# A change to a kernel

A Trainium2 kernel in raw Bass. Each change is traced through the code before it is run; then its result is given, and at the end why.

## The inputs

The reference program's inputs, by name, type and shape:

~~~text
x: float32 [2, 128, 512]
ctx_1024: float32 [2, 2048, 512]
L0_xattn_q_w: float32 [512, 512]
L0_xattn_q_b: float32 [512]
L0_xattn_k_w: float32 [512, 512]
L0_xattn_k_b: float32 [512]
L0_xattn_v_w: float32 [512, 512]
L0_xattn_v_b: float32 [512]
L0_xattn_o_w: float32 [512, 512]
L0_xattn_o_b: float32 [512]
L0_attn_Wq: float32 [512, 512]
L0_attn_Wk: float32 [512, 512]
L0_attn_Wv: float32 [512, 512]
L0_attn_Wbeta: float32 [512, 32]
L0_attn_bbeta: float32 [32]
L0_attn_Wo: float32 [512, 512]
L0_attn_bo: float32 [512]
L0_attn_ln_gamma: float32 [512]
L0_attn_ln_beta: float32 [512]
L0_ffn_gate_w: float32 [8, 512]
L0_ffn_gate_b: float32 [8]
L0_ffn_w1: float32 [8, 512, 1024]
L0_ffn_b1: float32 [8, 1024]
L0_ffn_w2: float32 [8, 1024, 512]
L0_ffn_b2: float32 [8, 512]
~~~

## The kernel

This version passes the check below. Parts that the changes do not touch are left out, as marked.

~~~python
from contextlib import ExitStack
import concourse.bass as bass
from concourse import mybir
F32 = mybir.dt.float32
BF16 = mybir.dt.bfloat16
F32R = mybir.dt.float32r
I32 = mybir.dt.int32
U32 = mybir.dt.uint32
ALU = mybir.AluOpType
ACT = mybir.ActivationFunctionType
AX = mybir.AxisListType
P = 128
NB = 2
D = 512
DC = D // P
H, HD = 16, 32
G = P // HD
WINDOW = 64
C = 2
E, FF = 8, 1024
FC = FF // P
RING = 3
SLOTS = P
# ... lines 24 to 26 left out
def build(nc, x, ctx_t, rope, wk, wv, wq, wo, aq, ak, av, ao, wbeta, bbeta, biases, norm_rows,
          gate_w, gate_b, w1, b1, w2, b2, out):
    with ExitStack() as ctx:
# ... lines 30 to 32 left out
        def sem(name):
            if name not in sems:
                sems[name] = ctx.enter_context(nc.semaphore(name))
            return sems[name]
        bank = [ctx.enter_context(nc.psum_tensor(f"bank{i}", [P, D], F32)) for i in range(8)]
# ... lines 38 to 44 left out
        wbeta_s = sb("wbeta_s", [P, DC, H * C])
        bbeta_s = sb("bbeta_s", [H * C, 1])
# ... lines 47 to 56 left out
        row_pick = sb("row_pick", [3 * H * C, H * C], BF16)
        iota8 = sb("iota8", [P, E])
        slot_no = sb("slot_no", [P, SLOTS])
        before = sb("before", [P, P], BF16)
# ... lines 61 to 65 left out
        veps = sb("veps", [P, 4, NB])
# ... lines 67 to 70 left out
        negmax = sb("negmax", [P, NB, G, DC])
        beta_e = sb("beta_e", [H * C, NB, P])
        beta_r = sb("beta_r", [H * C, NB, P])
        beta_p = sb("beta_p", [3 * H * C, NB, P], BF16)
# ... lines 75 to 83 left out
        gatepT = sb("gatepT", [E, NB, P])
# ... lines 85 to 95 left out
        vv = sb_early("vv", [P, NB, H, HD])
        row_sum = sb_early("row_sum", [P, NB, D])
        prob_sum = sb_early("prob_sum", [P, NB, G, DC])
        bias_s = sb_early("bias_s", [5, D])
        bias_part = sb_early("bias_part", [3 * HD, D], BF16)
        probs = [w[:, 0:4 * D].rearrange("p (j c k) -> p j c k", j=G, c=DC) for w in wide]
        probsT = [w[:, 4 * D:8 * D].rearrange("p (j c k) -> p j c k", j=G, c=DC) for w in wide]
        decay = [w[:, :].rearrange("p (h e t) -> p h e t", h=H, e=C) for w in wide]
        mixedT = qT
        acc = x_s
# ... lines 106 to 120 left out
        spreadT = sb("spreadT", [P, 3, NB * P], F32R)
# ... lines 122 to 128 left out
        y_hi = sb("y_hi", [P, D], F32R)
        y_lo = sb("y_lo", [P, D], F32R)
        g_rest = sb("g_rest", [P, NB, E])
        block = ctx.enter_context(nc.Block())
        def norms(n, b):
            return NB * n + b + 1 if n < 2 else 2 * NB + 2 * b + n - 1
        def normed(n, b):
            return NB * min(n, 2) + b + 1
        def heads(ap):
            return ap.rearrange("p (h d) -> p h d", h=H)
        @block.sync
        def _(sp):
# ... lines 141 to 161 left out
            def experts(turn):
                for e in range(E):
# ... lines 164 to 167 left out
                    elif n == 1:
                        sp.wait_ge(sem("out_psum2"), NB)
                    elif n == 2:
                        sp.wait_ge(sem("mixed2"), DC * NB)
                        sp.wait_ge(sem("x2_step"), 2 * NB)
                    elif n >= RING:
# ... lines 174 to 182 left out
            for b in range(NB):
                sp.wait_ge(sem("result"), b + 1)
                sp.dma_start(out[:, b, :], acc[:, b, :]).then_inc(sem("stored"), 16)
            sp.wait_ge(sem("stored"), 16 * NB)
        @block.gpsimd
        def _(pool):
# ... lines 189 to 191 left out
            for g in range(3):
# ... lines 193 to 196 left out
                rows = row_pick[g * H * C:(g + 1) * H * C, :]
                pool.affine_select(out=rows, in_=rows, compare_op=ALU.not_equal, fill=1.0, base=0,
                                   pattern=[[-1, H * C]], channel_multiplier=1).then_inc(sem("row_set"), 1)
            pool.wait_ge(sem("row_set"), 3)
            pool.affine_select(out=ident[:, :], in_=ident[:, :], compare_op=ALU.not_equal, fill=1.0, base=0,
                               pattern=[[-1, P]], channel_multiplier=1).then_inc(sem("ident_set"), 1)
            pool.memset(half_neg[:, :], -0.5).then_inc(sem("cleared"), 1)
            pool.memset(ident_h[:, :], 0.0).then_inc(sem("cleared"), 1)
            pool.memset(eye4[:, :, :], 0.0).then_inc(sem("cleared"), 1)
            pool.memset(ones_h[:, :], 1.0).then_inc(sem("ones_set"), 1)
            pool.memset(ones_row[:, :], 1.0).then_inc(sem("ones_set"), 1)
            pool.memset(ones_f[:, :], 1.0).then_inc(sem("ones_set"), 1)
            pool.memset(zero_h[:, :], 0.0).then_inc(sem("ones_set"), 1)
# ... lines 210 to 215 stand in the diff
                    sem("veps"), 1)
                pool.wait_ge(sem("veps"), norms(n, b))
                pool.tensor_tensor(rstd[:, n, b:b + 1], veps[:, n, b:b + 1], half_neg[:, 0:1], ALU.pow).then_inc(
                    sem("rstd"), 1)
            root(0, 0)
            root(0, 1)
            pool.wait_ge(sem("band_clear"), 1)
            pool.wait_ge(sem("array_awake"), 1)
# ... lines 224 to 227 left out
                               pattern=[[0, DC], [1, P]], channel_multiplier=-1).then_inc(sem("band_set"), 1)
            pool.affine_select(out=eye4[:, :, :], in_=eye4[:, :, :], compare_op=ALU.not_equal, fill=1.0, base=0,
                               pattern=[[0, 4], [-1, P]], channel_multiplier=1).then_inc(sem("eye_set"), 1)
            pool.iota(iota8[:, :], pattern=[[1, E]], base=0, channel_multiplier=0,
                      allow_small_or_imprecise_dtypes=True).then_inc(sem("iota_set"), 1)
            pool.iota(slot_no[:, :], pattern=[[1, SLOTS]], base=FIRST_SLOT, channel_multiplier=0,
                      allow_small_or_imprecise_dtypes=True).then_inc(sem("iota_set"), 1)
# ... lines 235 to 252 stand in the diff
                pool.wait_ge(sem("x_hi"), b + 1)
                pool.tensor_tensor(x_lo[:, b, :], xn[:, b, :], x_hi[:, b, :].bitcast(F32), ALU.subtract).then_inc(
                    sem("x_lo"), 1)
        @block.scalar
        def _(act):
            def load(name, dst, src):
                act.dma_start(dst, src).then_inc(sem(name), 16)
            load("rope_in", rope_s[:, :, :], rope)
            def split_bias():
                act.wait_ge(sem("bias_in"), 16)
                act.wait_ge(sem("bias_clear"), 1)
                for k in range(3):
                    if k:
                        act.wait_ge(sem("bias_rest"), k)
                    act.activation(bias_part[HD * k:HD * k + 5, :], bias_s[:, :], ACT.Copy).then_inc(
                        sem("bias_part"), 1)
            def transposed(name, b, i, dst):
                act.wait_ge(sem(name + "_psum"), b + 1)
                act.activation(dst[:, :, b, :], bank[4 * b + i][:, :].rearrange("p (c t) -> p c t", c=DC),
                               ACT.Copy).then_inc(sem(name + "_sb"), 1)
            def values(name, b, i, n):
                act.wait_ge(sem(name + "_psum"), n)
                act.activation(vv[:, b, :, :], heads(bank[i][:, :]), ACT.Copy).then_inc(sem(name + "_sb"), 1)
# ... lines 276 to 282 left out
            def exps(b, js):
                for j in js:
                    n = b * G + j
# ... lines 286 to 290 left out
            def probs_transposed(b):
                for j in range(G):
                    act.wait_ge(sem("probT_psum"), b * G + j + 1)
                    act.activation(probsT[b][:, j].rearrange("p c k -> p (c k)"), bank[4 * b + j][:, :],
                                   ACT.Copy).then_inc(sem("probT_sb"), 1)
            def beta_exp(b):
                act.wait_ge(sem("beta_logit"), b + 1)
                act.activation(beta_e[:, b, :], beta_r[:, b, :], ACT.Exp, scale=-1.0).then_inc(sem("beta_exp"), 1)
            def row_sums(b):
                act.wait_ge(sem("sums_psum"), b + 1)
                for half in range(2):
                    cols = slice(half * 2 * P, (half + 1) * 2 * P)
                    act.activation(row_sum[:, b, cols], bank[4 * b + 1][:, cols], ACT.Copy, bias=DEN_EPS).then_inc(
                        sem("row_sum"), 1)
# ... lines 305 to 307 left out
            def row_high(b):
                act.wait_ge(sem("xn"), normed(3, b))
                act.activation(x_hi[:, b, :], xn[:, b, :], ACT.Copy).then_inc(sem("x_hi"), 1)
# ... lines 311 to 316 left out
            exps(0, range(G))
# ... lines 318 to 320 left out
            exps(1, range(G))
# ... lines 322 to 331 left out
            feature("q2T", 1, 0, qT)
            feature("k2T", 1, 1, kT)
            row_sums(1)
            row_high(0)
            transposed("x2nT", 0, 3, tT)
            row_high(1)
            gate_exp(0)
            transposed("x2nT", 1, 3, tT)
# ... lines 340 to 347 stand in the diff
                act.wait_ge(sem("back_psum"), n + 1)
                act.activation(slot_gate[:, n % 3:n % 3 + 1], bank[3][:, D - 1:D], ACT.Copy)
                act.activation(spreadT[:, n % 3, :], bank[3][:, 0:NB * P // 2].bitcast(BF16), ACT.Copy).then_inc(
                    sem("spreadT_sb"), 1)
            def experts(turn):
                for e in range(E):
                    n = turn * E + e
                    s = n % RING
# ... lines 356 to 358 left out
                    for half in range(2):
                        if n >= 1:
                            act.wait_ge(sem(("w2_used", "y_psum")[half]), n)
                        rows = slice(4 * half, 4 * half + 4)
                        act.activation(w2_hi[:, rows, :], w2_s[s][:, rows, :], ACT.Copy).then_inc(sem("w2_hi"), 1)
                    for half in range(2):
                        act.wait_ge(sem("hid_psum"), 2 * n + half + 1)
                        rows = slice(4 * half, 4 * half + 4)
                        for m in range(4 * half, 4 * half + 4):
                            ins = act.activation(hid[:, m, :], bank[half][:, (m % 4) * P:(m % 4 + 1) * P], ACT.Relu,
                                                 bias=b1_s[:, e, m:m + 1])
                        ins.then_inc(sem("hid_sb"), 1)
                        act.wait_ge(sem("hid_sb"), 2 * n + half + 1)
                        act.activation(hid_hi[:, rows, :], hid[:, rows, :], ACT.Copy).then_inc(sem("hid_hi"), 1)
                    if turn == 0 and e < E - 1 or turn == 1 and e < E - 1:
                        gathered(n + 1)
                    act.wait_ge(sem("y_psum"), n + 1)
                    if n >= 1:
# ... lines 377 to 382 stand in the diff
            with act.If(act.value_load(overflow[0:1, 0:1], min_val=0, max_val=1) > 0):
                gathered(E)
                experts(1)
        @block.tensor
        def _(pe):
            def project(name, b, i, lhs, w, ready, bias=None, between=None, inputs=None):
                o = bank[4 * b + i][:, :]
                if bias is not None:
                    add_bias(b, i, bias, start=True)
                for c in range(DC):
# ... lines 393 to 396 left out
                    mm = pe.matmul(o, lhs(c, b), w[:, c, :], start=(bias is None and c == 0), stop=(c == DC - 1))
                    if c == DC - 1:
                        mm.then_inc(sem(name), 1)
# ... lines 400 to 406 left out
            def turn(name, b, i, src):
                for c in range(DC):
                    mm = pe.transpose(bank[4 * b + i][:, c * P:(c + 1) * P], src[:, b, c * P:(c + 1) * P],
                                      ident[:, :])
                mm.then_inc(sem(name + "_psum"), 1)
            def keep_clock(i, n, after=None):
                if after is not None:
                    pe.wait_ge(sem(after[0]), after[1])
                for _ in range(n):
                    pe.matmul(bank[i][:, :], ident_h[:, :], band[:, :, :].rearrange("p c k -> p (c k)"),
                              start=True, stop=True, skip_group_check=True)
# ... lines 418 to 434 left out
            def values(b):
# ... lines 436 to 441 left out
                for c in range(DC):
                    mm = pe.matmul(bank[i][:, :], from_ctx(c, b), wv_s[:, c, :], start=False, stop=(c == DC - 1))
                mm.then_inc(sem("v_psum"), 1)
# ... lines 445 to 457 left out
            def mask(b, j):
                if b == 1 and j % 2 == 1:
                    pe.wait_ge(sem("v_sb"), (j + 1) // 2)
                elif j != 1:
                    pe.wait_ge(sem(("qT_sb", None, "q_rope", "kT_sb")[j]), b + 1)
                pe.matmul(bank[4 * b + j][:, :], ident_h[:, :], band[:, :, :].rearrange("p c k -> p (c k)"),
                          start=True, stop=False, skip_group_check=True)
            def scores(b, js):
                if js[0] == 0:
                    mask(b, 0)
                for c in range(DC):
                    for j in js:
                        mm = pe.matmul(bank[4 * b + j][:, c * P:(c + 1) * P], head(qT, j, c, b), head(kT, j, c, b),
                                       start=False, stop=(c == DC - 1), skip_group_check=True)
                        if c == DC - 1:
                            mm.then_inc(sem("score_psum"), 1)
            def probs_turned(b, js, fill=2):
                for j in js:
                    keep_clock(4 * b + j, fill, ("exp", b * G + j + 1))
                    pe.wait_ge(sem("prob"), b * G + j + 1)
                    for c in range(DC):
                        mm = pe.transpose(bank[4 * b + j][:, c * P:(c + 1) * P], probs[b][:, j, c, :], ident[:, :])
                    mm.then_inc(sem("probT_psum"), 1)
            def mix(b, name, ready, weights, rows=None):
                if rows is None:
                    pe.wait_ge(sem(ready), b * G + G)
                else:
                    for j in range(G):
                        pe.wait_ge(sem(ready), b * G + max(j + 1, 2))
                        mm = pe.matmul(bank[4 * b + 1][HD * j:HD * (j + 1), :], ones_f[:, :], rows(j),
                                       start=True, stop=True, skip_group_check=True)
                    mm.then_inc(sem("sums_psum"), 1)
                for c in range(DC):
                    for j in range(G):
                        mm = pe.matmul(bank[4 * b][HD * j:HD * (j + 1), c * P:(c + 1) * P], vv[:, b, G * c + j, :],
                                       weights(j, c), start=True, stop=True, skip_group_check=True)
                mm.then_inc(sem("pv" + name + "_psum"), 1)
# ... lines 495 to 501 left out
            def beta_logits(b):
                pe.wait_ge(sem("wbeta_in"), 16)
                pe.wait_ge(sem("x1nT_sb"), b + 1)
                for c in range(DC):
                    mm = pe.matmul(bank[4 * b][0:H * C, 0:P], wbeta_s[:, c, :], tT[:, c, b, :],
                                   start=(c == 0), stop=(c == DC - 1))
                mm.then_inc(sem("beta_psum"), 1)
            def spread(b, i):
                n = b * H // 2 + i
                o = bank[4 * b + 3 * (i % 2)]
                if i == 0:
                    pe.wait_ge(sem("beta_parts"), 3 * (b + 1))
                elif i == 1:
# ... lines 515 to 517 left out
                for k in range(2 * C):
                    mm = pe.matmul(o[:, k * P:(k + 1) * P],
                                   row_pick[:, 2 * C * i + k:2 * C * i + k + 1].to_broadcast((3 * H * C, P)),
                                   beta_p[:, b, :], start=True, stop=True, skip_group_check=True)
                mm.then_inc(sem("spread_psum"), 1)
            def spreads(b, steps):
                def between(c):
                    for i in steps.get(c, ()):
# ... lines 526 to 529 left out
            def keys2(b, of=0, steps={}):
                project("k2_psum", b, 2, from_tT, ak_s, "ak_in", between=spreads(of, steps))
            def values2(b, of=0, steps={}):
                project("v2_psum", b, 3, from_tT, av_s, "av_in", between=spreads(of, steps))
            def queries2_turned(b):
                pe.wait_ge(sem("q2_rope"), b + 1)
                pe.wait_ge(sem("decay_scan"), (b + 1) * H // 2)
# ... lines 537 to 540 left out
            def align(b):
                pe.wait_ge(sem("v2_sb"), b + 1)
                pe.wait_ge(sem("q2T_sb"), b + 1)
                pe.wait_ge(sem("k2T_sb"), b + 1)
                for c, j in [(c, j) for js in ((0, 1), (2, 3)) for c in range(DC) for j in js]:
                    mm = pe.matmul(bank[4 * b + j][:, c * P:(c + 1) * P], head(kT, j, c, b), head(qT, j, c, b),
                                   start=True, stop=True, skip_group_check=True)
                    if c == DC - 1:
                        mm.then_inc(sem("align_psum"), 1)
            def mix2(b):
                mix(b, "2", "gated", lambda j, c: decay[b][:, G * c + j, 0, :],
# ... lines 552 to 558 stand in the diff
            def inputs3_turned(b):
                pe.wait_ge(sem("xn"), normed(3, b))
                turn("x2nT", b, 3, xn)
            def logits(b):
                pe.wait_ge(sem("gate_in"), 16)
                pe.wait_ge(sem("ones_set"), 4)
                pe.wait_ge(sem("gateb_in"), 16)
                pe.wait_ge(sem("x2nT_sb"), b + 1)
                pe.matmul(bank[4 * b][:, 0:E], ones_row[:, :], gateb_s[:, :], start=True, stop=False)
                for c in range(DC):
                    mm = pe.matmul(bank[4 * b][:, 0:E], tT[:, c, b, :], gate_s[:, c, :],
                                   start=False, stop=(c == DC - 1))
                mm.then_inc(sem("logit_psum"), 1)
            pe.wait_ge(sem("band_clear"), 1)
            for _ in range(10):
                mm = pe.matmul(bank[7][:, :], band[:, 0, :], band[:, :, :].rearrange("p c k -> p (c k)"),
                               start=True, stop=True, skip_group_check=True)
            mm.then_inc(sem("array_awake"), 1)
# ... lines 577 to 587 left out
            keep_clock(1, 3)
            for j in range(1, G):
# ... lines 590 to 592 left out
            keep_clock(5, 4)
# ... lines 594 to 597 left out
            for j in range(1, G):
# ... lines 599 to 604 left out
            probs_turned(1, range(G))
# ... lines 606 to 620 left out
            spread(1, 5)
            keep_clock(2, 4, ("k2_rope", 1))
            align(0)
            spread(1, 6)
            spread(1, 7)
            mix2(0)
            queries2_turned(1)
            keys2_turned(1)
# ... lines 629 to 642 stand in the diff
            keep_clock(5, 4, ("gate_step", 7 + 4))
            pe.wait_ge(sem("before_set"), 1)
            pe.wait_ge(sem("picked"), NB)
            pe.matmul(bank[7][:, 0:E], before[:, :], picked[:, 0, :], start=True, stop=True, skip_group_check=True)
            pe.matmul(bank[7][:, E:2 * E], ones_h[:, :], picked[:, 0, :], start=True, stop=False,
                      skip_group_check=True)
            pe.matmul(bank[7][:, E:2 * E], before[:, :], picked[:, 1, :], start=False, stop=True,
                      skip_group_check=True)
            for b in range(NB):
                mm = pe.matmul(bank[7][:, 2 * E:3 * E], ones_h[:, :], picked[:, b, :], start=(b == 0),
                               stop=(b == NB - 1), skip_group_check=True)
            mm.then_inc(sem("rank_psum"), 1)
            def gather(p):
                pe.wait_ge(sem("onehot_pair"), p + 1)
                if p == 0:
                    pe.wait_ge(sem("x_lo"), NB)
                for c in range(DC):
                    for b in range(NB):
                        for k, part in enumerate((x_hi, x_lo)):
                            mm = pe.matmul(bank[(2, 7)[c // 2]][:, (c % 2) * 2 * SLOTS:(c % 2 + 1) * 2 * SLOTS],
# ... lines 663 to 669 stand in the diff
                    pe.wait_ge(sem("spreadT_sb"), n)
                s = onehot[:, n % 2]
                e = n % E
                for b in range(NB):
                    pe.transpose(bank[3][:, b * P // 2:(b + 1) * P // 2].bitcast(BF16), s[:, b, :], ident_h[:, :])
                if n == 0:
                    pe.wait_ge(sem("gate_parts"), 3)
                for b in range(NB):
                    for k in range(3):
                        mm = pe.matmul(bank[3][:, D - 1:D], s[:, b, :], gate_part[:, k, b, e:e + 1],
                                       start=(b == 0 and k == 0), stop=(b == NB - 1 and k == 2),
# ... lines 681 to 691 stand in the diff
                    n = turn * E + e
                    s = n % RING
                    pe.wait_ge(sem(f"w1_in{s}"), 16 * (n // RING + 1))
                    pe.wait_ge(sem("xg_sb"), n // 2 + 1)
                    for m in range(FC):
                        if n >= 1 and m % 4 == 0:
                            pe.wait_ge(sem("hid_sb"), 2 * (n - 1) + m // 4 + 1)
                        for c in range(DC):
                            mm = pe.matmul(bank[m // 4][:, (m % 4) * P:(m % 4 + 1) * P],
                                           w1_s[s][:, c, m * P:(m + 1) * P],
                                           xg[:, c, n % 2 * SLOTS:(n % 2 + 1) * SLOTS],
                                           start=(c == 0), stop=(c == DC - 1), skip_group_check=True)
                        if m % 4 == 3:
                            mm.then_inc(sem("hid_psum"), 1)
# ... lines 706 to 711 left out
                    for half in range(2):
                        pe.wait_ge(sem("hid_lo"), 2 * n + half + 1)
                        pe.wait_ge(sem("w2_split"), 2 * n + half + 1)
                        for m in range(4 * half, 4 * half + 4):
                            for k, (h, w) in enumerate(((hid_hi, w2_hi), (hid_hi, w2_lo), (hid_lo, w2_hi))):
                                mm = pe.matmul(bank[6][:, :], h[:, m, :], w[:, m, :], start=(m == 0 and k == 0),
                                               stop=(m == FC - 1 and k == 2), skip_group_check=True)
                        if half == 0:
                            mm.then_inc(sem("w2_used"), 1)
                    mm.then_inc(sem("y_psum"), 1)
            pe.wait_ge(sem("gatep"), NB)
            for b in range(NB):
                pe.transpose(bank[6][0:E, b * P:(b + 1) * P], gatep[:, b, :], ident[:, :]).then_inc(
                    sem("gateT_psum"), 1)
            keep_clock(5, 2)
            gather(0)
            way_back(0)
            pe.wait_ge(sem("gateT_sb"), 1)
            pe.wait_ge(sem("b2_in"), 16)
            for b in range(NB):
                pe.matmul(bank[4 + b][:, :], gatepT[:, b, :], b2_s[:, :], start=True, stop=False,
                          skip_group_check=True)
# ... lines 734 to 742 left out
            for b in range(NB):
                pe.matmul(bank[4 + b][:, 0:1], ident_h[:, :], zero_h[:, :], start=False, stop=True,
                          skip_group_check=True).then_inc(sem("sum_psum"), 1)
        @block.vector
        def _(dve):
            def moments(n, b, src):
                if n == 3:
                    dve.wait_ge(sem("x2_step"), 2 * b + 2)
                dve.bn_stats(bstat[:, b, :], src[:, b, :]).then_inc(sem("stat"), 1)
                dve.wait_ge(sem("stat"), norms(n, b))
                dve.bn_aggr(mv[:, n, b, :], bstat[:, b, :]).then_inc(sem("var"), 1)
            def normalise(n, b, src, dst):
                dve.wait_ge(sem("rstd"), norms(n, b))
                dve.tensor_scalar(dst[:, b, :], src[:, b, :], mv[:, n, b, 0:1], rstd[:, n, b:b + 1],
                                  ALU.subtract, ALU.mult).then_inc(sem("xn"), 1)
            def bias_rest():
                for k in range(2):
                    dve.wait_ge(sem("bias_part"), k + 1)
                    dve.tensor_tensor(bias_s[:, :], bias_s[:, :], bias_part[HD * k:HD * k + 5, :],
                                      ALU.subtract).then_inc(sem("bias_rest"), 1)
            turned = [0]
            def rotate(name, b, i, tables, dst, before=None):
# ... lines 765 to 767 left out
                cos = rope_s[:, tables:tables + 1, :].to_broadcast((P, H, HD))
                sin = rope_s[:, tables + 1:tables + 2, :].to_broadcast((P, H, HD))
                half = HD // 2
# ... lines 771 to 773 left out
                dve.tensor_tensor(rb[:, :, 0:half], u[:, :, half:HD], sin[:, :, 0:half], ALU.mult).then_inc(
                    sem("rope_term"), 1)
                dve.tensor_tensor(rb[:, :, half:HD], u[:, :, 0:half], sin[:, :, half:HD], ALU.mult).then_inc(
# ... lines 777 to 781 left out
            def row_maxima(b, js):
                for j in js:
                    n = b * G + j
# ... lines 785 to 787 left out
            def divide(b, js):
                for j in js:
                    n = b * G + j
# ... lines 791 to 796 left out
            def probs_transposed(b, j):
                dve.wait_ge(sem("probT_psum"), b * G + j + 1)
                dve.tensor_copy(probsT[b][:, j].rearrange("p c k -> p (c k)"), bank[4 * b + j][:, :]).then_inc(
                    sem("probT_sb"), 1)
            def mixed1(b):
                dve.wait_ge(sem("pv1_psum"), b + 1)
                for half in range(2):
                    cs, cols = slice(2 * half, 2 * half + 2), slice(half * 2 * P, (half + 1) * 2 * P)
# ... lines 805 to 807 left out
            def divide2(b, *between):
                def inverse(c):
                    if c % 2 == 0:
                        dve.wait_ge(sem("row_sum"), 2 * b + c // 2 + 1)
                    part = row_sum[:, b, c * P:(c + 1) * P]
                    dve.reciprocal(part, part).then_inc(sem("inverse"), 1)
                inverse(0)
                inverse(1)
                if between:
                    between[0](*between[1:])
                dve.wait_ge(sem("pv2_psum"), b + 1)
                for c in range(DC):
                    dve.wait_ge(sem("inverse"), DC * b + c + 1)
                    dve.tensor_tensor(mixedT[:, c, b, :], bank[4 * b][:, c * P:(c + 1) * P],
                                      row_sum[:, b, c * P:(c + 1) * P], ALU.mult).then_inc(sem("mixed2"), 1)
                    if c + 2 < DC:
                        inverse(c + 2)
            def residual1(b):
                dve.wait_ge(sem("out_psum1"), b + 1)
                dve.tensor_tensor(x1[:, b, :], bank[4 * b + 2][:, :], x_s[:, b, :], ALU.add).then_inc(sem("x1_sb"), 1)
                dve.wait_ge(sem("x1_sb"), b + 1)
                moments(1, b, x1)
            def beta_logit(b):
                dve.wait_ge(sem("beta_psum"), b + 1)
                dve.wait_ge(sem("bbeta_in"), 16)
# ... lines 833 to 861 stand in the diff
                for i in steps:
                    dve.wait_ge(sem("spread_psum"), b * H // 2 + i + 1)
                    dve.tensor_tensor_scan(decay[b][:, 2 * i:2 * i + 2].rearrange("p h e t -> p (h e t)"),
                                           bank[4 * b + 3 * (i % 2)][:, :], eye4[:, :, :].rearrange("p r t -> p (r t)"), 0.0,
                                           ALU.mult, ALU.add).then_inc(sem("decay_scan"), 1)
            def linear(name, b, i, dst):
                dve.wait_ge(sem(name + "_exp"), b + 1)
                dve.scalar_tensor_tensor(out=dst[:, :, b, :],
# ... lines 870 to 872 left out
            def gate_scores(b):
                dve.wait_ge(sem("decay_sum"), (b + 1) * H // 2)
                for j in range(G):
                    dve.wait_ge(sem("align_psum"), b * G + j + 1)
                    d = decay[b][:, :, 0, :].rearrange("p (c j) t -> p j c t", j=G)[:, j]
                    dve.tensor_tensor(d, bank[4 * b + j][:, :].rearrange("p (c t) -> p c t", c=DC), d,
                                      ALU.mult).then_inc(sem("gated"), 1)
            def residual2(b):
                dve.wait_ge(sem("out_psum2"), b + 1)
                dve.tensor_tensor(rope_a[:, b, :], bank[4 * b + 2][:, :], xn[:, b, :], ALU.add).then_inc(
                    sem("hh_sb"), 1)
                dve.wait_ge(sem("hh_sb"), b + 1)
                moments(2, b, rope_a)
            def residual2_rest(b):
                dve.wait_ge(sem("norm_in"), 16)
                dve.wait_ge(sem("var"), norms(2, b))
                dve.wait_ge(sem("x1_beta"), b + 1)
                dve.scalar_tensor_tensor(out=rope_b[:, b, :], in0=rope_a[:, b, :], scalar=mv[:, 2, b, 0:1],
                                         in1=norm_s[:, 0, :], op0=ALU.subtract, op1=ALU.mult).then_inc(
                    sem("x2_step"), 1)
                dve.wait_ge(sem("x2_step"), 2 * b + 1)
                dve.wait_ge(sem("rstd"), norms(2, b))
                dve.scalar_tensor_tensor(out=acc[:, b, :], in0=rope_b[:, b, :], scalar=rstd[:, 2, b:b + 1],
                                         in1=x1[:, b, :], op0=ALU.mult, op1=ALU.add).then_inc(sem("x2_step"), 1)
# ... lines 897 to 929 left out
            moments(0, 0, x_s)
            moments(0, 1, x_s)
# ... lines 932 to 938 left out
            row_maxima(0, range(G))
# ... lines 940 to 949 left out
            mixed1(0)
            divide(1, range(G))
            residual1(0)
            normalise(1, 0, x1, xn)
            mixed1(1)
            beta_logit(0)
            beta(0)
            residual1(1)
# ... lines 958 to 968 stand in the diff
            scans(1, (0, 1, 2, 3))
            rotate("k2", 1, 2, 2, kr, before="q2")
            scans(1, (4, 5))
            gate_scores(0)
            scans(1, (6, 7))
            divide2(0)
            linear("q2T", 1, 0, qT)
            linear("k2T", 1, 1, kT)
# ... lines 977 to 983 stand in the diff
            moments(3, 1, acc)
            normalise(3, 1, acc, xn)
            route(0)
            route(1)
            dve.wait_ge(sem("rank_psum"), 1)
            dve.scalar_tensor_tensor(out=place[:, 0].rearrange("p b e -> p (b e)"), in0=bank[7][:, 0:NB * E],
                                     scalar=float(FIRST_SLOT), in1=pick[:, 0, :, :].rearrange("p b e -> p (b e)"),
# ... lines 991 to 994 left out
            dve.wait_ge(sem("iota_set"), 2)
            def one_hot(n):
                if n >= 2:
                    dve.wait_ge(sem("back_psum"), n - 1)
                turn, e = divmod(n, E)
                for b in range(NB):
                    ins = dve.tensor_scalar(onehot[:, n % 2, b, :], slot_no[:, :], place[:, turn, b, e:e + 1], None,
                                            ALU.is_equal)
# ... lines 1003 to 1009 stand in the diff
                        ins = dve.tensor_scalar(onehot_pair[:, p % 2, b, i * SLOTS:(i + 1) * SLOTS], slot_no[:, :],
                                                place[:, turn, b, e:e + 1], None, ALU.is_equal)
                ins.then_inc(sem("onehot_pair"), 1)
            def experts(turn):
                for e in range(E):
                    n = turn * E + e
                    s = n % RING
                    for half in range(2):
                        dve.wait_ge(sem("w2_hi"), 2 * n + half + 1)
                        rows = slice(4 * half, 4 * half + 4)
                        dve.tensor_tensor(w2_lo[:, rows, :], w2_s[s][:, rows, :], w2_hi[:, rows, :].bitcast(F32),
                                          ALU.subtract).then_inc(sem("w2_split"), 1)
                    for half in range(2):
                        dve.wait_ge(sem("hid_hi"), 2 * n + half + 1)
                        rows = slice(4 * half, 4 * half + 4)
                        dve.tensor_tensor(hid_lo[:, rows, :], hid[:, rows, :], hid_hi[:, rows, :].bitcast(F32),
                                          ALU.subtract).then_inc(sem("hid_lo"), 1)
# ... lines 1027 to 1030 left out
                    dve.wait_ge(sem("y_hi"), n + 1)
                    dve.scalar_tensor_tensor(out=y_lo[:, :], in0=bank[6][:, :], scalar=slot_gate[:, n % 3:n % 3 + 1],
                                             in1=y_hi[:, :].bitcast(F32), op0=ALU.mult,
                                             op1=ALU.subtract).then_inc(sem("y_lo"), 1)
            one_hot_pair(0)
            one_hot(0)
            for k in range(3):
                src = gatep if k == 0 else g_rest
                dve.tensor_copy(gate_part[:, k], src[:, :, :]).then_inc(sem("gate_parts"), 1)
                dve.wait_ge(sem("gate_parts"), k + 1)
                if k < 2:
                    dve.tensor_tensor(g_rest[:, :, :], src[:, :, :], gate_part[:, k], ALU.subtract).then_inc(
                        sem("g_rest"), 1)
                    dve.wait_ge(sem("g_rest"), k + 1)
            one_hot(1)
            dve.tensor_scalar(place[:, 1], place[:, 0], -float(SLOTS), None, ALU.add).then_inc(sem("place_step"), 1)
# ... lines 1047 to 1055 stand in the diff
            with dve.If(dve.value_load(overflow[0:1, 0:1], min_val=0, max_val=1) > 0):
                one_hot_pair(E // 2)
                one_hot(E)
                one_hot(E + 1)
                experts(1)
            for b in range(NB):
                dve.wait_ge(sem("sum_psum"), b + 1)
                dve.tensor_tensor(acc[:, b, :], bank[4 + b][:, :], acc[:, b, :], ALU.add).then_inc(sem("result"), 1)
def kernel(**inputs):
# ... lines 1065 to 1070 left out
    half = HD // 2
    freq = (1.0 / 10000.0 ** (np.arange(half, dtype=np.float32) / half)).astype(np.float32)
# ... lines 1073 to 1077 left out
    arrays = {
# ... lines 1079 to 1086 left out
        "bbeta": np.ascontiguousarray(i["L0_attn_bbeta"].reshape(H * C, 1)),
# ... lines 1088 to 1104 left out
~~~

## The check

Each version is built for the chip and then run in the instruction-level simulator with its race detector on. The run must end, and the outputs must be finite and agree with the reference within bounds. A version can fail by a data race, a semaphore race, a deadlock, NaN or inf, wrong values, a read of memory that it has not written, or a refusal by the build. The simulator fills memory that was never written with NaN and refuses most reads of bytes that still belong to an earlier tile. The race detector takes semaphore waits and drains, with what follows from them, as order. Queue order serves between TensorE's matmuls and transposes, except in the row-tile case below; on another engine it does not order a compute instruction's write after an earlier compute instruction's read, whatever the distance. It also counts as data races, when nothing orders them, two engines on one PSUM bank and 32-partition quadrant, reads included; two matmuls from different row tiles of one tiling mode into one bank and quadrant; and two Pool instructions in which different Q7 cores both read or both write the same 16 partitions, the cores being counted from each operand's start partition. A wait on an engine's compute instruction covers its earlier compute instructions. Most reads of SBUF or PSUM bytes last written under another tensor's name are refused, padding included.

## Change 1, to the kernel above

~~~diff
--- before.py
+++ after.py
@@ -210,6 +210,25 @@
             pool.wait_ge(sem("cleared"), 5)
             pool.affine_select(out=ident_h[:, :], in_=ident_h[:, :], compare_op=ALU.not_equal, fill=1.0, base=0,
                                pattern=[[-1, P]], channel_multiplier=1).then_inc(sem("ident_set"), 1)
+            def beta_parts(b):
+                chain, n = sem("beta_rest"), 4 * b
+                be, br = beta_e[:, b, :], beta_r[:, b, :]
+                hc, part = H * C, sem("beta_parts")
+                pool.wait_ge(sem("beta"), b + 1)
+                pool.memset(br[:, 0:1], 0.0).then_inc(chain, 1)
+                pool.wait_ge(chain, n + 1)
+                pool.tensor_copy(beta_p[0:hc, b, :], br).then_inc(part, 1)
+                pool.wait_ge(part, 3 * b + 1)
+                pool.tensor_tensor(be, br, beta_p[0:hc, b, :], ALU.subtract).then_inc(chain, 1)
+                pool.wait_ge(chain, n + 2)
+                pool.tensor_copy(beta_p[hc:2 * hc, b, :], be).then_inc(part, 1)
+                pool.wait_ge(part, 3 * b + 2)
+                pool.tensor_copy(br, beta_p[hc:2 * hc, b, :]).then_inc(chain, 1)
+                pool.wait_ge(chain, n + 3)
+                pool.tensor_tensor(be, be, br, ALU.subtract).then_inc(chain, 1)
+                pool.wait_ge(chain, n + 4)
+                pool.tensor_copy(beta_p[2 * hc:3 * hc, b, :], be).then_inc(part, 1)
+                pool.wait_ge(part, 3 * b + 3)
             def root(n, b):
                 pool.wait_ge(sem("var"), norms(n, b))
                 pool.tensor_scalar(veps[:, n, b:b + 1], mv[:, n, b, 1:2], LN_EPS, None, ALU.add).then_inc(
@@ -235,18 +254,23 @@
             pool.wait_ge(sem("ones_set"), 1)
             pool.affine_select(out=before[:, :], in_=ones_h[:, :], compare_op=ALU.is_gt, fill=0.0, base=0,
                                pattern=[[1, P]], channel_multiplier=-1).then_inc(sem("before_set"), 1)
-            root(1, 0)
-            root(1, 1)
             pool.wait_ge(sem("norm_in"), 16)
             for b in range(NB):
+                root(1, b)
                 pool.wait_ge(sem("xn"), normed(1, b))
                 pool.tensor_tensor(x1[:, b, :], x1[:, b, :], norm_s[:, 1, :], ALU.add).then_inc(sem("x1_beta"), 1)
-            for b in range(NB):
-                for i in range(H // 2):
+                if b == 0:
+                    beta_parts(0)
+            def decay_sums(b, steps):
+                for i in steps:
                     pool.wait_ge(sem("decay_scan"), b * H // 2 + i + 1)
                     d = decay[b][:, 2 * i:2 * i + 2]
                     pool.tensor_tensor(d[:, :, 0, :], d[:, :, 0, :], d[:, :, 1, :], ALU.add).then_inc(
                         sem("decay_sum"), 1)
+            decay_sums(0, range(2))
+            beta_parts(1)
+            decay_sums(0, range(2, H // 2))
+            decay_sums(1, range(H // 2))
             for b in range(NB):
                 root(2, b)
                 root(3, b)
@@ -340,8 +364,8 @@
             gate_exp(1)
             def gathered(n):
                 if n % 2 == 0:
-                    act.wait_ge(sem("gather_psum"), n // 2 + 1)
                     for half, i in enumerate((2, 7)):
+                        act.wait_ge(sem("gather_psum"), n + half + 1)
                         ins = act.activation(xg[:, 2 * half:2 * half + 2, :].rearrange("p c n -> p (c n)"),
                                              bank[i][:, :], ACT.Copy)
                     ins.then_inc(sem("xg_sb"), 1)
@@ -377,6 +401,9 @@
                         act.wait_ge(sem("returned"), n)
                     act.activation(y_hi[:, :], bank[6][:, :], ACT.Copy, scale=slot_gate[:, n % 3:n % 3 + 1]).then_inc(
                         sem("y_hi"), 1)
+            act.wait_ge(sem("gateT_psum"), NB)
+            act.activation(gatepT[:, :, :].rearrange("p b t -> p (b t)"), bank[6][0:E, 0:NB * P], ACT.Copy).then_inc(
+                sem("gateT_sb"), 1)
             act.wait_ge(sem("b1_in"), 16)
             experts(0)
             act.wait_ge(sem("overflow_set"), 1)
@@ -552,7 +579,10 @@
                     lambda j: decay[b][:, :, 0, :].rearrange("p (c j) t -> p j c t", j=G)[:, j])
             def out2(b):
                 def waiting(c):
-                    keep_clock(1, 2, ("row_sum", 2) if c == 0 else None)
+                    if c == 0:
+                        keep_clock(1, 1, ("row_sum", 2))
+                    elif c < 3:
+                        keep_clock(1, 1)
                 pe.wait_ge(sem("gated"), G * b + 3)
                 project("out_psum2", b, 2, from_mixedT, ao_s, "ao_in", bias=4, inputs="mixed2",
                         between=waiting if b == 0 else None)
@@ -629,14 +659,14 @@
             out2(0)
             align(1)
             mix2(1)
-            keep_clock(6, 6, ("gated", 2 * G))
+            keep_clock(6, 3, ("gated", 2 * G))
             out2(1)
             inputs3_turned(0)
             logits(0)
-            keep_clock(6, 4, ("hh_sb", NB))
-            keep_clock(6, 4, ("var", norms(2, 1)))
-            keep_clock(6, 4, ("x2_step", 2 * NB))
-            keep_clock(6, 4, ("var", norms(3, 1)))
+            keep_clock(6, 3, ("hh_sb", NB))
+            keep_clock(6, 3, ("var", norms(2, 1)))
+            keep_clock(6, 3, ("x2_step", 2 * NB))
+            keep_clock(6, 3, ("var", norms(3, 1)))
             inputs3_turned(1)
             logits(1)
             keep_clock(5, 6)
@@ -663,7 +693,8 @@
                                            part[:, b, c * P:(c + 1) * P], onehot_pair[:, p % 2, b, :],
                                            start=(b == 0 and k == 0), stop=(b == NB - 1 and k == 1),
                                            skip_group_check=True)
-                mm.then_inc(sem("gather_psum"), 1)
+                    if c % 2 == 1:
+                        mm.then_inc(sem("gather_psum"), 1)
             def way_back(n):
                 pe.wait_ge(sem("onehot"), n + 1)
                 if n >= 1:
@@ -681,11 +712,11 @@
                                        skip_group_check=True)
                 mm.then_inc(sem("back_psum"), 1)
             def give_back(n):
-                pe.wait_ge(sem("y_lo"), n + 1)
-                for b in range(NB):
-                    w = spreadT[:, n % 3, b * P:(b + 1) * P]
-                    pe.matmul(bank[4 + b][:, :], w, y_hi[:, :], start=False, stop=False, skip_group_check=True)
-                    mm = pe.matmul(bank[4 + b][:, :], w, y_lo[:, :], start=False, stop=False, skip_group_check=True)
+                for half, y in (("y_hi", y_hi), ("y_lo", y_lo)):
+                    pe.wait_ge(sem(half), n + 1)
+                    for b in range(NB):
+                        mm = pe.matmul(bank[4 + b][:, :], spreadT[:, n % 3, b * P:(b + 1) * P], y[:, :],
+                                       start=False, stop=False, skip_group_check=True)
                 mm.then_inc(sem("returned"), 1)
             def experts(turn):
                 for e in range(E):
@@ -833,29 +864,14 @@
                 dve.tensor_scalar(beta_r[:, b, :], bank[4 * b][0:H * C, 0:P], bbeta_s[:, 0:1], -80.0,
                                   ALU.add, ALU.max).then_inc(sem("beta_logit"), 1)
             def beta(b):
-                chain, n = sem("beta_step"), 7 * b
+                chain, n = sem("beta_step"), 2 * b
                 be, br = beta_e[:, b, :], beta_r[:, b, :]
                 dve.wait_ge(sem("beta_exp"), b + 1)
                 dve.tensor_scalar(be, be, 1.0, None, ALU.add).then_inc(chain, 1)
                 dve.wait_ge(chain, n + 1)
                 dve.reciprocal(br, be).then_inc(chain, 1)
                 dve.wait_ge(chain, n + 2)
-                dve.tensor_scalar(br, br, 0.001, 0.999, ALU.max, ALU.min).then_inc(chain, 1)
-                dve.wait_ge(chain, n + 3)
-                dve.memset(br[:, 0:1], 0.0).then_inc(chain, 1)
-                dve.wait_ge(chain, n + 4)
-                hc, part = H * C, sem("beta_parts")
-                dve.tensor_copy(beta_p[0:hc, b, :], br).then_inc(part, 1)
-                dve.wait_ge(part, 3 * b + 1)
-                dve.tensor_tensor(be, br, beta_p[0:hc, b, :], ALU.subtract).then_inc(chain, 1)
-                dve.wait_ge(chain, n + 5)
-                dve.tensor_copy(beta_p[hc:2 * hc, b, :], be).then_inc(part, 1)
-                dve.wait_ge(part, 3 * b + 2)
-                dve.tensor_copy(br, beta_p[hc:2 * hc, b, :]).then_inc(chain, 1)
-                dve.wait_ge(chain, n + 6)
-                dve.tensor_tensor(be, be, br, ALU.subtract).then_inc(chain, 1)
-                dve.wait_ge(chain, n + 7)
-                dve.tensor_copy(beta_p[2 * hc:3 * hc, b, :], be).then_inc(part, 1)
+                dve.tensor_scalar(br, br, 0.001, 0.999, ALU.max, ALU.min).then_inc(sem("beta"), 1)
             def scans(b, steps):
                 if b == 0 and 0 in steps:
                     dve.wait_ge(sem("eye_set"), 1)
@@ -958,11 +974,11 @@
             normalise(1, 1, x1, xn)
             rotate("q2", 0, 1, 2, qr, before="q")
             beta_logit(1)
-            scans(0, (0, 1, 2, 3))
+            scans(0, (0, 1))
+            beta(1)
+            scans(0, (2, 3))
             rotate("k2", 0, 2, 2, kr, before="q2")
-            scans(0, (4, 5))
-            beta(1)
-            scans(0, (6, 7))
+            scans(0, (4, 5, 6, 7))
             rotate("q2", 1, 1, 2, qr, before="q")
             linear("q2T", 0, 0, qT)
             linear("k2T", 0, 1, kT)
@@ -977,7 +993,8 @@
             residual2(0)
             gate_scores(1)
             residual2_rest(0)
-            divide2(1, moments, 3, 0, acc)
+            divide2(1)
+            moments(3, 0, acc)
             normalise(3, 0, acc, xn)
             residual2(1)
             residual2_rest(1)
@@ -1003,7 +1020,7 @@
                 ins.then_inc(sem("onehot"), 1)
             def one_hot_pair(p):
                 if p >= 2:
-                    dve.wait_ge(sem("gather_psum"), p - 1)
+                    dve.wait_ge(sem("gather_psum"), 2 * (p - 1))
                 for i in range(2):
                     turn, e = divmod(2 * p + i, E)
                     for b in range(NB):
@@ -1047,9 +1064,6 @@
             dve.wait_ge(sem("place_step"), 3)
             dve.tensor_scalar(most[:, 1:2], most[:, 0:1], float(SLOTS), None, ALU.is_gt).then_inc(sem("place_step"), 1)
             dve.wait_ge(sem("place_step"), 4)
-            dve.wait_ge(sem("gateT_psum"), NB)
-            dve.tensor_copy(gatepT[:, :, :].rearrange("p b t -> p (b t)"), bank[6][0:E, 0:NB * P]).then_inc(
-                sem("gateT_sb"), 1)
             dve.tensor_copy(overflow[:, :], most[:, 1:2]).then_inc(sem("overflow_set"), 1)
             experts(0)
             dve.wait_ge(sem("overflow_set"), 1)
~~~

### Trace

1. The hunks in order.
   - Pool gains `beta_parts(b)`: `beta_e`, `beta_r`, `beta_p`, semaphores `beta`, `beta_rest`, `beta_parts`.
   - Pool order: the `norm_in` wait moves ahead of `root(1, b)`, `beta_parts(0)` enters the loop, and `decay_sums` is split as 2, `beta_parts(1)`, 6, 8.
   - ScalarE `gathered`: one `gather_psum` wait per half, banks 2 and 7.
   - ScalarE takes the `gatepT` copy from bank 6.
   - `out2` and several `keep_clock` calls run fewer filler matmuls.
   - `gather` increments `gather_psum` twice per pair.
   - `give_back` runs the `y_hi` matmuls first, then the `y_lo` ones.
   - VectorE `beta` shrinks to three instructions, and `beta_step` goes from 7 to 2 per b.
   - VectorE order: `beta(1)` moves to after `scans(0, (0, 1))`, and `moments(3, 0, acc)` to after `divide2(1)`.
   - `one_hot_pair` waits for `2 * (p - 1)`.
   - VectorE loses its `gateT_psum` wait and copy.

2. Counts of `beta_parts`. `chain` is incremented by the memset, a subtract, the copy back and a subtract: 4 per b. For b=0 the waits are 1, 2, 3, 4. For b=1, n=4 and they are 5, 6, 7, 8. `part` gives 1, 2, 3, then 4, 5, 6, and the waits 3b+1, 3b+2, 3b+3 fit. PE's `spread(b, 0)` waits for 3(b+1), reached only after the third copy. On VectorE, n=2b and the waits are 1, 2 and then 3, 4, against two increments per b. Counts agree.

3. Data of `beta_parts`. VectorE writes `br` with the clamp and increments `beta`; Pool waits `beta >= b + 1` before its memset of column 0. That wait also covers VectorE's reciprocal, which read `be`, so Pool's overwrite of `be` is ordered. Each subsequent Pool operation is preceded by a wait on its producer. The first part is br rounded to bf16; the remainder goes to `be`; the second part is rounded from it; `br` receives the second part as fp32; the last remainder becomes part three. This is the removed VectorE arithmetic, with the memset still after the clamp.

4. Can Pool's cores collide? Partitions 32 to 63 of `beta_p` are written from an operand starting at 32, and 64 to 95 from one starting at 64, while the preceding `x1` add spans 128 partitions. Before the write at 32 stands `pool.wait_ge(chain, n + 2)`, and a wait covers Pool's earlier instructions, the `x1` add or the decay sums included. The read at 32 follows `part` 3b+2, the write at 64 follows `chain` n+4, and `pool.wait_ge(part, 3 * b + 3)` stands before the next full-width instruction. The Trainium skill's GPSIMD page says consecutive Pool instructions are no barrier between cores. All operands are SBUF; both inputs of each subtract start at partition 0. Legal and ordered.

5. Does Pool's new order block? `root(1, 0)` needs `var` 3 from `residual1(0)`; the `x1` add needs `xn` 3 from `normalise(1, 0)`; `beta_parts(0)` needs `beta` 1 from `beta(0)`. VectorE runs all three before `residual1(1)`, which gives `var` 4 for `root(1, 1)`. `normalise(1, 1)` comes next and needs that `rstd`. No cycle with VectorE. `norm_in` is a load whose issue is not printed; a wait before it that depends on `rstd` 3 could not be seen.

6. Pool then does decay sums 0 and 1 (`decay_scan` 1 and 2), waits `beta` 2, then does the other 6 and 8. `decay_sum` totals 8 before batch 1 and 16 at the end, which `gate_scores` expects. VectorE's `scans(0, (0, 1))` precede `beta(1)`, so both of Pool's needs are met in its order. `eye_set` and `band_set` are signalled earlier on Pool.

7. Can `beta(1)` hang in its earlier place? It needs `beta_exp` 2, whose input `beta_logit(1)` is already issued. The old place followed scans 0 to 5 and `rotate("k2", 0, ...)`. If ScalarE had a wait before `beta_exp(1)` that needs scan 2 or later, a cycle would arise. The ScalarE order there (lines 322 to 331) is left out, so this remains a risk without evidence. Waits on `beta_step` in unprinted PE lines would likewise be affected; none is printed.

8. Did the moved `beta(1)` waits protect anything? They stood between `rotate("k2", 0)` and `rotate("q2", 1)`, where term buffers may be reused. In the new order, scans 4 to 7 lie between. Each waits `spread_psum`; a later spread rewriting bank 0 or 3 needs an earlier scan's read, and a completed later scan covers the rotate before it. The `decay_scan` wait of `spread` is in lines 515 to 517, left out, as are part of `rotate`'s own waits. No printed line shows a gap.

9. Gather counts. c=0,1 fill bank 2 and c=2,3 fill bank 7, with an increment after c=1 and c=3. For p=0 the values are 1, 2; ScalarE at n=0 waits 1 then 2. For n=2 it waits 3, 4; for n=8 it waits 9, 10, which is p=4. ScalarE reads bank 2 while PE writes bank 7: different banks. The next pair's gather must follow ScalarE's reads; PE's experts loop waits `xg_sb >= n // 2 + 1`, unchanged. `one_hot_pair(4)` waits 6, meaning pairs 0 to 2 are complete, and it reuses the slot of pair 2. For general p, 2(p-1) means pair p-2 complete. Closed.

10. `xg` is rewritten in `gathered(n + 1)`, after both `hid_psum` waits of n (2n+2), so PE has finished reading it. The earlier start of the first half does not pass those waits.

11. `give_back(n)`: `y_hi` n+1 comes from a ScalarE instruction after the `spreadT` copy of n on that queue, and the wait covers it. PE and VectorE both only read `y_hi`. ScalarE rewrites `y_hi` after `returned` n, incremented on the last `y_lo` matmul; VectorE rewrites `y_lo` after the next `y_hi`, hence after it too. Both batches get y_hi and y_lo once. PE writes banks 4 and 5 while bank 6 is read. The `y_lo` wait still orders reuse of bank 6.

12. `gatepT`: PE increments `gateT_psum` twice, and ScalarE waits 2 and copies `bank[6][0:E, 0:256]`. PE then uses banks 5, 2, 7 and 3 before `gateT_sb` 1, and writes bank 6 only in experts. PE needs only `gatep` for the transposes, so ScalarE's wait ahead of `experts(0)` cannot close a cycle. Did VectorE's lost wait order `w2_lo` against PE's earlier reads? VectorE waits `w2_hi` 1, and ScalarE issues that after its own `gateT_psum` wait, so the order persists.

13. `moments(3, 0, acc)`: `stat` runs 5 (n=2, b=0), 6 (n=3, b=0), 7, 8; `norms` gives 5, 6, 7, 8. `bstat[:, 0]` was last read by the aggregate whose `var` 5 is waited in `residual2_rest(0)`. `x2_step` 2 is waited. `divide2(1)` needs `pv2_psum` 2, reached through `gate_scores(1)`, without `moments`. `normalise(3, 0)` follows and Pool's `root(3, 0)` is free to run.

14. Filler: `out2(0)` still waits `row_sum` 2 at c==0 before bank 1 is overwritten. The other calls keep their waits and lose only matmuls whose results nobody reads.

15. No printed line leads to a fault. The riskiest new access is Pool's write of `beta_p` at partition 32 from other cores than the previous full-width operation, closed by `pool.wait_ge(chain, n + 2)`. What remains is the unprinted ScalarE order around `beta_exp(1)`, where a deadlock would be the first failure. The forecast is a pass.

Verdict before the run: it passes the check (chance of passing: 83 in 100).

### Result

The version passed the check.

## Why change 1 passed

A near version failed with a data race:

~~~text
RaceCondition: Serialization hazard (Pool instruction with Q7 core 0 writing SBUF partitions 64-79 then Pool instruction with Q7 core 4 writing SBUF partitions 64-79): the earlier instruction is Pool instruction #40 and engine Pool is only synchronized with Pool instructions through #39 when the current instruction issues; two Q7 cores both reading, or both writing, the same 16 SBUF partitions at the same time can corrupt data and hang the Pool engine (seen on trn2 hardware). Make the Pool engine wait for the earlier instruction's completion before it issues the current one.
Earlier instruction:
[cut]
~~~

From that version to this one (the hunks that bear on the fault; 8 others are left out):

~~~diff
--- before.py
+++ after.py
@@ -229,4 +229,5 @@
                 pool.wait_ge(chain, n + 4)
                 pool.tensor_copy(beta_p[2 * hc:3 * hc, b, :], be).then_inc(part, 1)
+                pool.wait_ge(part, 3 * b + 3)
             def root(n, b):
                 pool.wait_ge(sem("var"), norms(n, b))
~~~

The easiest place to break is the end of `beta_parts(b)`. With `hc` = 32, the copy into `beta_p[2 * hc:3 * hc, b, :]` starts at partition 64. Counted from that start, Q7 core 0 writes partitions 64-79. The next Pool compute instruction is full width from partition 0, so core 4 writes 64-79. After `beta_parts(0)` it is the `veps` write of `root(1, 1)`; after `beta_parts(1)` it is a decay sum.

The waits in front of those, on `var` and `decay_scan`, are met by VectorE and say nothing about Pool's last copy. Only `pool.wait_ge(part, 3 * b + 3)` orders it. The near version lacks that line, and its message names exactly this pair of cores and partitions. Instruction #40 is likely the copy of b = 0; the message does not name the tensor.

The deciding rule is in the message: two cores writing the same 16 partitions need a Pool wait between them. The skill's GPSIMD page agrees that consecutive Pool instructions are no barrier. Inside the chain, `chain` n+2, `part` 3b+2, `chain` n+3 and `chain` n+4 each stand between a write of `be`, `beta_p` or `br` and its read. In the kernel before the change VectorE wrote `beta_p`, so no Q7 cores were involved.

On a chip. No chip run of this version is shown, and a pass in the simulator leaves that open.

The trace in hindsight. The forecast was right. Step 4 decided it: it saw starts at 32 and 64 against full-width neighbours and quoted `pool.wait_ge(part, 3 * b + 3)` as the wait before the next full-width instruction, the line the near version lacks. Step 15 ranked the start-32 write as riskiest instead; that one is closed too. Steps 7 and 8 rested on left-out lines (the ScalarE order around `beta_exp(1)`, the rest of `rotate`, the waits in `spread`), as did step 5 on the `norm_in` load and step 9 on where `gather` stands in PE's loop. The pass settles those doubts for the check: no cycle and no race there.

To carry over. When a chain of partition-offset copies moves from VectorE to Pool, check that a Pool wait on its own last offset write stands before the next Pool instruction that starts at another partition; waits on other engines' semaphores need not cover it.
